# A change to a kernel

A Trainium2 kernel in Tile. Each change is traced through the code before it is run; then its result is given, and at the end why.

## The inputs

From the reference program:

~~~python
kernel_name = 'mk_gnn_ffn_d1_gnn_r8_7ced3d'
~~~

The reference program's inputs, by name, type and shape:

~~~text
x: float32 [12500, 256]
src: int32 [200000]
dst: int32 [200000]
L0_gnn_W1: float32 [256, 256]
L0_gnn_b1: float32 [256]
L0_gnn_W2: float32 [256, 256]
L0_gnn_b2: float32 [256]
L0_gnn_W3: float32 [256, 256]
L0_gnn_b3: float32 [256]
L0_ffn_attention_mask: float32 [8, 1, 1, 512]
L0_ffn_wr: float32 [256, 1]
L0_ffn_br: float32 [1]
L0_ffn_w1: float32 [256, 1024]
L0_ffn_b1: float32 [1024]
L0_ffn_w2: float32 [1024, 256]
L0_ffn_b2: float32 [256]
~~~

## The kernel

This version passes the check below. Parts that the changes do not touch are left out, as marked.

~~~python
import math
from contextlib import ExitStack
import concourse.bass as bass
import concourse.tile as tile
from concourse import mybir
from concourse._compat import with_exitstack
from concourse.bass import ds
F32 = mybir.dt.float32
BF16 = mybir.dt.bfloat16
I32 = mybir.dt.int32
AF = mybir.ActivationFunctionType
OP = mybir.AluOpType
AX = mybir.AxisListType
DVE = mybir.EngineType.DVE
P = 128
N = 12500
D = 256
E = 200000
H = 4 * D
NB = (N + P - 1) // P
TAIL = N - (NB - 1) * P
GT = 4
GE = GT * P
NT = (E + P - 1) // P
NG = (NT + GT - 1) // GT
TC = (NT + P - 1) // P
UG = (E + NB * (GE - 1)) // GE
UT = UG * GT
# ... lines 29 to 33 left out
GP = 8
GQ = (NG + GP - 1) // GP
GC = P // GP
# ... lines 37 to 39 left out
SC = 32
# ... lines 41 to 44 left out
HOT = NP * WB
PASSES = (3, NP, 2)
BUILT = (3, 1, 0)
# ... lines 48 to 50 left out
U = P // 2
CHUNKS = (128, 128, 24, 10, 6, 4) + 10 * (2,)
PAIRED = 5
# ... lines 54 to 65 left out
R = 16
KEPT = 88
YB = 9
PARTS = 3
# ... lines 70 to 89 left out
):
# ... lines 91 to 93 left out
    const = ctx.enter_context(tc.tile_pool(name="const", bufs=1))
    small = ctx.enter_context(tc.tile_pool(name="small", bufs=2))
    dram = ctx.enter_context(tc.tile_pool(name="dram", bufs=1, space=bass.MemoryType.DRAM))
    slots = dram.tile([P * UT, 2], I32, name="slots")
    counts = [dram.tile([NS, P, 2 * WB, HB * U], BF16, name=f"counts{p}") for p in range(NP)]
# ... lines 99 to 103 left out
    iota = const.tile([P, P], F32, name="iota")
    nc.gpsimd.iota(iota, pattern=[[1, P]], base=0, channel_multiplier=0, allow_small_or_imprecise_dtypes=True)
    iota_h = const.tile([P, P], BF16, name="iota_h")
    nc.vector.tensor_copy(iota_h, iota)
    iota_g = const.tile([P, P, GT], BF16, name="iota_g")
    nc.vector.tensor_copy(iota_g, iota[:, :, None].to_broadcast([P, P, GT]))
    col_less = const.tile([P, P], F32, name="col_less")
    nc.gpsimd.iota(col_less, pattern=[[1, P]], base=0, channel_multiplier=-1, allow_small_or_imprecise_dtypes=True)
    pcol = const.tile([P, 1], F32, name="pcol")
    nc.gpsimd.iota(pcol, pattern=[[0, 1]], base=0, channel_multiplier=1, allow_small_or_imprecise_dtypes=True)
    ident = const.tile([P, P], F32, name="ident")
    nc.vector.tensor_scalar(ident, col_less, 0.0, None, op0=OP.is_equal)
    before = const.tile([P, P], F32, name="before")
    nc.vector.tensor_scalar(before, col_less, 0.0, None, op0=OP.is_gt)
    ones = const.tile([P, P], F32, name="ones")
    nc.vector.memset(ones, 1.0)
    eps = const.tile([P, 1], F32, name="eps")
    nc.vector.memset(eps, EPS)
    mean = const.tile([P, NB], F32, name="mean")
    rstd = const.tile([P, NB], F32, name="rstd")
    weight = const.tile([P, NB], F32, name="weight")
    dis = const.tile([P, NB], F32, name="dis")
    of_graph = ExitStack()
    graph = of_graph.enter_context(tc.tile_pool(name="graph", bufs=1))
    idx = graph.tile([P, UT], I32, name="idx")
    lo = graph.tile([P, UT], BF16, name="lo")
    here = graph.tile([P, UG], F32, name="here")
    there = graph.tile([P, UG], F32, name="there")
    block_at = graph.tile([1, UG], I32, name="block_at")
    ring_at = graph.tile([1, NG], I32, name="ring_at")
    cnt = graph.tile([P, NB], F32, name="cnt")
    unruly = graph.tile([1, 1], I32, name="unruly")
    bad = const.tile([P, 9], F32, name="bad")
    nc.vector.memset(bad, 0.0)
    begin = graph.tile([P, HOT], I32, name="begin")
# ... lines 139 to 150 stand in the diff
    nc.vector.tensor_scalar(odd_i, prow, 1, None, op0=OP.bitwise_and)
    odd = graph.tile([P, 1], F32, name="odd")
    nc.vector.tensor_copy(odd, odd_i)
    odd_at = graph.tile([P, 1], F32, name="odd_at")
    nc.vector.tensor_scalar(odd_at, odd, float(NB), None, op0=OP.mult)
    own_half = graph.tile([P, P], F32, name="own_half")
    nc.vector.tensor_scalar(own_half, iota, float(U), None, op0=OP.is_ge)
    nc.vector.tensor_scalar(own_half, own_half, odd, None, op0=OP.is_equal)
    pair = graph.tile([P, U], F32, name="pair")
    half_row = graph.tile([P, 1], F32, name="half_row")
    nc.vector.tensor_tensor(half_row, pcol, odd, OP.subtract)
    nc.vector.tensor_scalar(half_row, half_row, 0.5, None, op0=OP.mult)
    nc.vector.tensor_scalar(pair, iota[:, :U], half_row, None, op0=OP.is_equal)
    layer_w = ((gw1, gb1), (gw2, gb2), (gw3, gb3))
    def layer_product(pool, i):
        wt = pool.tile([P, DC, D], F32, name="gw", bufs=1)
        nc.scalar.dma_start(wt, layer_w[i][0].rearrange("(c p) f -> p c f", p=P))
        return wt
    def on_all(pool, v, n, name):
        t = pool.tile([P, n], F32, name=name, bufs=1)
        nc.scalar.dma_start(t, rows(v, n))
        return t
    def groups():
        b = 0
        while b < NB:
            n = min(GB, NB - b)
            if b + n == NB and TAIL < P and n > 1:
                n -= 1
            yield b, n
            b += n
# ... lines 181 to 216 left out
    def in_lanes(steps):
        lanes = []
        steps = iter(steps)
        while True:
            lanes = [lane for lane in lanes if next(lane, "end") != "end"]
            lane = next(steps, None)
            if lane is not None:
                next(lane)
                lanes.append(lane)
            elif not lanes:
                break
    of_first = ExitStack()
    first_pool = of_first.enter_context(tc.tile_pool(name="first", bufs=2))
    x_all = first_pool.tile([P, NB + 1, D], F32, name="x_all", bufs=1)
    CC = (GQ + GC - 1) // GC
    first_of = first_pool.tile([P, CC], I32, name="first_of", bufs=1)
    nc.vector.memset(first_of, 0)
    with nc.allow_non_contiguous_dma(reason="one target of each group"):
# ... lines 235 to 245 left out
    dt = first_pool.tile([P, TC * P], F32, name="dt", bufs=1)
    sf = first_pool.tile([P, TC, P], F32, name="sf", bufs=1)
    high = first_pool.tile([P, GT, GQ * GP], BF16, name="high", bufs=1)
    digit = first_pool.tile([P, GT, GQ * GP], BF16, name="digit", bufs=1)
    nc.gpsimd.memset(high, -1.0)
# ... lines 251 to 258 left out
    nc.vector.tensor_scalar(own_group, iota[:, :GP], p_f[:, 0:1], None, op0=OP.is_equal)
    own_digit = first_pool.tile([P, 16], F32, name="own_digit", bufs=1)
    nc.vector.tensor_scalar(own_digit, iota[:, :16], p_f[:, 1:2], None, op0=OP.is_equal)
# ... lines 262 to 264 left out
    with ExitStack() as s:
        edges = s.enter_context(tc.tile_pool(name="tiles", bufs=1))
        psum = s.enter_context(tc.tile_pool(name="ps_tiles", bufs=2, space=bass.MemoryType.PSUM))
        nc.gpsimd.memset(lo, -1.0)
        of = []
        full = TC * P if E == TC * P * P else (TC - 1) * P
        for k, (v, fill) in enumerate(((dst, -1), (src, 0))):
            raw = edges.tile([P, TC, P], I32, name=f"raw{k}")
            if full < NT:
                nc.gpsimd.memset(raw[:, TC - 1, :], fill)
            nc.sync.dma_start(raw[:, : full // P, :], v[: full * P].rearrange("(c t e) -> t c e", t=P, e=P))
            more = E // P - full
            if more:
                nc.sync.dma_start(
                    raw[:more, TC - 1, :], v[full * P : (full + more) * P].rearrange("(t e) -> t e", e=P)
                )
            if ER:
                nc.sync.dma_start(
                    raw[more : more + 1, TC - 1, :ER], v[E - ER : E].rearrange("(t e) -> t e", t=1)
                )
            rawf = edges.tile([P, TC, P], F32, name=f"rawf{k}") if k == 0 else sf
            (nc.vector if k == 0 else nc.gpsimd).tensor_copy(rawf, raw)
            of.append(rawf)
        load_x(x_all)
        for c in range(0, TC, 4):
            n = min(4, TC - c)
# ... lines 291 to 296 left out
        di = edges.tile([P, TC * P], I32, name="di")
# ... lines 298 to 300 left out
        hi_i = edges.tile([P, NG * GT], I32, name="hi_i")
        nc.vector.memset(hi_i[:, NT:], -1)
        nc.vector.tensor_scalar(hi_i[:, :NT], li, 3, None, op0=OP.logical_shift_right)
        by_place = lambda t: t.rearrange("p (g j) -> p j g", j=GT)
        nc.vector.tensor_copy(high[:, :, :NG], by_place(hi_i))
        lo_i = edges.tile([P, NG * GT], I32, name="lo_i")
# ... lines 307 to 309 left out
        if ER:
            no = edges.tile([P, 1], F32, name="no")
            nc.vector.tensor_scalar(no, dt[:, NT - 1 : NT], 0.0, float(2 * P), op0=OP.min, op1=OP.mult)
            at = (NT - 1) % GT
            nc.vector.tensor_tensor(
                high[:, at, NG - 1 : NG], high[:, at, NG - 1 : NG], no, OP.add
# ... lines 316 to 326 left out
    for first in range(0, FROM_DVE, 26):
        end = min(first + 26, FROM_DVE)
        of_x.append((first, end, *first_stats(first_pool, x_all, first, end), OP.add))
    def last_stats():
# ... lines 331 to 337 left out
        of_x.append((FROM_DVE, NB, mv[:, :, 0], sd, OP.subtract))
    sq = graph.tile([P, NB], F32, name="sq")
# ... lines 340 to 342 left out
    with ExitStack() as s:
        hot = s.enter_context(tc.tile_pool(name="hot0", bufs=2))
        edges = s.enter_context(tc.tile_pool(name="count", bufs=1))
# ... lines 346 to 348 left out
        nc.vector.tensor_copy(iota_q, iota[:, :16, None].to_broadcast([P, 16, GP]))
# ... lines 350 to 352 left out
        for q0, q1 in ((0, half), (half, GQ)):
            n = q1 - q0
            for j in range(GT):
                of_q = lambda t: t[:, j, q0 * GP : q1 * GP].rearrange("p (q g) -> p q g", g=GP)[:, :, None, :]
                t_h = hot.tile([P, GQ - half, 16, GP], BF16, name="t_h")
                nc.vector.tensor_tensor(
                    t_h[:, :n], of_q(high).to_broadcast([P, n, 16, GP]),
                    iota_q[:, None, :, :].to_broadcast([P, n, 16, GP]), OP.is_equal,
                )
                t_d = hot.tile([P, GQ - half, GP, GP], BF16, name="t_d")
                nc.vector.tensor_tensor(
                    t_d[:, :n], of_q(digit).to_broadcast([P, n, GP, GP]),
                    iota_q[:, None, :GP, :].to_broadcast([P, n, GP, GP]), OP.is_equal,
                )
                for k in range(n):
                    q = q0 + k
                    nc.tensor.matmul(
# ... lines 370 to 372 left out
                        stop=(j == GT - 1 and (q % per_bank == per_bank - 1 or q == GQ - 1)),
# ... lines 374 to 376 left out
        per = edges.tile([P, CC, P], F32, name="per")
# ... lines 378 to 380 left out
        for c in range(CC):
            k0, n = c * GC, min(GC, GQ - c * GC)
            own = hot.tile([P, GC * GP, GP], F32, name="own_c", bufs=1)
            nc.vector.tensor_tensor(
                own[:, : n * GP, :], flat[:, k0 : k0 + n].rearrange("p k d g -> p (k d) g"),
                own_group[:, None, :].to_broadcast([P, n * GP, GP]), OP.mult,
            )
            of_c = hot.tile([P, GC, GP], F32, name="of_c")
            nc.vector.tensor_reduce(
                of_c[:, :n].rearrange("p k d -> p (k d)"), own[:, : n * GP, :], AX.X, OP.add
            )
            wide = hot.tile([P, GC, 16, GP], F32, name="wide")
            nc.vector.tensor_tensor(
                wide[:, :n], of_c[:, :n, None, :].to_broadcast([P, n, 16, GP]),
                own_digit[:, None, :, None].to_broadcast([P, n, 16, GP]), OP.mult,
# ... lines 396 to 401 left out
            nc.vector.tensor_copy(per[:, c, :], p_per[:, c, :])
        low = edges.tile([P, CC], I32, name="low")
        nc.vector.tensor_scalar(low, first_of, P - 1, None, op0=OP.bitwise_and)
        lowf = edges.tile([P, CC], F32, name="lowf")
        nc.vector.tensor_copy(lowf, low)
# ... lines 407 to 412 left out
        for g in range(CC):
            for k, op in ((0, OP.is_ge), (1, OP.is_lt)):
                at = edges.tile([P, NB], F32, name=f"at_b{g}{k}")
                nc.vector.tensor_scalar(at, iota[:, :NB], blkf[:, k, g : g + 1], None, op0=OP.is_equal)
                part = edges.tile([P, P], F32, name=f"part{g}{k}")
                nc.vector.tensor_scalar(part, iota, lowf[:, g : g + 1], None, op0=op)
                parts[g, k] = at, part
        pdeg = pairs_of.rearrange("p m k d g -> p (m k d g)")[:, :NB]
        for g in range(CC):
            for k in range(2):
                at, part = parts[g, k]
                nc.vector.tensor_tensor(part, part, per[:, g, :], OP.mult)
                nc.tensor.matmul(pdeg, part, at, start=(g == 0 and k == 0), stop=(g == CC - 1 and k == 1))
# ... lines 426 to 428 left out
    def group_starts(work, psum):
        p0 = psum.tile([P, NG], F32, name="p0")
        nc.tensor.matmul(p0, ones[0:1, :], dt[0:1, 0 : NG * GT : GT], start=True, stop=True)
# ... lines 432 to 436 left out
        nc.vector.tensor_scalar(block_at[:, :NG], b0, float(NB - 1), float(D), op0=OP.min, op1=OP.mult)
        slot_b = work.tile([1, NG], I32, name="slot_b")
        nc.vector.tensor_scalar(slot_b, b0, R - 1, None, op0=OP.bitwise_and)
        nc.vector.tensor_scalar(ring_at, slot_b, float(D), None, op0=OP.mult)
# ... lines 441 to 446 left out
        nc.vector.tensor_scalar(there[:, :NG], rf, pcol, None, op0=OP.is_gt)
        yield
        for c in range(0, TC, 4):
            n = min(4, TC - c)
# ... lines 451 to 458 left out
        far = work.tile([P, NG, GT], F32, name="far")
        nc.vector.tensor_tensor(
            far, dt[:, : NG * GT].rearrange("p (g t) -> p g t", t=GT),
            p0[:, :, None].to_broadcast([P, NG, GT]), OP.subtract,
# ... lines 463 to 465 left out
        nc.vector.scalar_tensor_tensor(farf, farf, -float(P - 1), farf, op0=OP.add, op1=OP.mult)
        if NT < NG * GT:
# ... lines 468 to 471 left out
        nc.vector.tensor_reduce(bad[:, 0:1], farf, AX.X, OP.max)
# ... lines 473 to 476 left out
        for e in sorted(set(ends)):
            if groups_done(e) < NG:
                nc.vector.memset(least[:, groups_done(e) : groups_done(e) + 1], float(e * P))
        nc.vector.tensor_tensor(least, p0[0:1, :], least, OP.is_lt)
        nc.vector.tensor_reduce(bad[0:1, 8:9], least, AX.X, OP.max)
        yield
        for k, h in enumerate(sorted(set(PASSES))):
            t = first_group(h * WB) * GT
            nc.vector.tensor_scalar(bad[:, 2 + k : 3 + k], dt[:, t - 1 : t], float(h * WB * P), None, op0=OP.is_ge)
        yield
    def sort_edges():
        with ExitStack() as s:
            edges = s.enter_context(tc.tile_pool(name="edges", bufs=1))
            hot = s.enter_context(tc.tile_pool(name="hot", bufs=2))
            work = s.enter_context(tc.tile_pool(name="work", bufs=2))
            slot = edges.tile([P, UT, 2], I32, name="slot")
# ... lines 493 to 514 left out
            if ER:
                sent = edges.tile([P, 1], F32, name="sent")
                nc.vector.tensor_scalar(sent, pcol, float(ER), float(2 * NB), op0=OP.is_ge, op1=OP.mult)
# ... lines 518 to 521 left out
            def one_hot(of, c, n, width, name):
                t = hot.tile([P, HC if name != "rank" else RC, width], BF16, name=f"oh_{name}")
                nc.vector.tensor_tensor(
                    t[:, :n, :],
                    of[:, c : c + n, None].to_broadcast([P, n, width]),
                    iota_h[:, None, :width].to_broadcast([P, n, width]),
                    OP.is_equal,
# ... lines 529 to 531 left out
            with tc.tile_pool(name="ps_deg", bufs=1, space=bass.MemoryType.PSUM) as psum:
# ... lines 533 to 543 left out
                nc.vector.tensor_scalar(n_i[:NB], pn[:NB], float(GE - 1), None, op0=OP.add)
# ... lines 545 to 550 left out
                nc.vector.tensor_scalar(base, pb, float(GE), None, op0=OP.mult)
# ... lines 552 to 556 left out
                nc.gpsimd.iota(past, pattern=[[1, UG]], base=0, channel_multiplier=0, allow_small_or_imprecise_dtypes=True)
# ... lines 558 to 560 left out
                nc.vector.tensor_scalar(block_at, pu, float(NB - 1), float(D), op0=OP.min, op1=OP.mult)
            nc.vector.memset(here, 1.0)
            nc.vector.memset(there, 0.0)
            psum = s.enter_context(tc.tile_pool(name="ps_sort", bufs=2, space=bass.MemoryType.PSUM))
            def rank(c, n, base, pos):
                oh = one_hot(hi, c, n, NB, "rank")
                pr = psum.tile([P, RC + 1, NB], F32, name="pr")
                nc.tensor.matmul(
                    pr[:, : n + 1, :], ones[0:1, :], base[:, None, :].to_broadcast([1, n + 1, NB]), start=True, stop=False
# ... lines 570 to 574 left out
                nc.scalar.copy(nxt, pr[0:1, n, :])
                own = hot.tile([P, RC, NB], F32, name="own")
                nc.vector.tensor_tensor(own[:, :n, :], pr[:, :n, :], oh[:, :n, :], OP.mult)
                nc.vector.tensor_reduce(pos, own[:, :n, :], AX.X, OP.add)
                return nxt
            scattered = []
            def scatter(c, n, pos):
                pi = hot.tile([P, 3, SC], I32, name="pi")
# ... lines 583 to 585 left out
                at = hot.tile([P, SC], I32, name="at")
                nc.vector.scalar_tensor_tensor(
                    at[:, :n], pi[:, 1, :n], float(UT), pi[:, 2, :n], op0=OP.mult, op1=OP.add
                )
                for j in range(n):
                    m = ER if c + j == EC else P
                    st = nc.gpsimd.indirect_dma_start(
                        out=slots,
                        out_offset=bass.IndirectOffsetOnAxis(ap=at[:m, j : j + 1], axis=0),
# ... lines 595 to 599 left out
                    scattered.append(st.ins.name)
            for c in range(0, NCOL, SC):
                n = min(SC, NCOL - c)
                pos = hot.tile([P, SC], F32, name="pos")
# ... lines 604 to 613 left out
    def begins(work, psum):
# ... lines 615 to 618 left out
        pa = psum.tile([P, HOT], F32, name="pa_b")
        nc.tensor.matmul(pa, before, cnt[:, :HOT], start=True, stop=False)
        nc.tensor.matmul(pa, total[:NB].to_broadcast([NB, P]), before[:NB, :HOT], start=False, stop=True)
        yield
        reach = work.tile([P, HOT], F32, name="reach")
        nc.vector.tensor_scalar(reach, pa, float(E - P * len(CHUNKS)), None, op0=OP.is_gt)
        nc.vector.tensor_reduce(bad[:, 4:5], reach, AX.X, OP.max)
        nc.vector.tensor_scalar(begin, pa, float(E - P * len(CHUNKS)), None, op0=OP.min)
        for c in range(1, len(CHUNKS)):
            nc.vector.tensor_scalar(more_at[:, c - 1 : c], begin[:, 0:1], float(c * P), None, op0=OP.add)
        yield
        cap = work.tile([P, HOT], F32, name="cap")
        nc.vector.memset(cap[:, 1:PAIRED], float(P))
        nc.vector.memset(cap[:, PAIRED:], float(U))
        have = work.tile([P, len(CHUNKS)], F32, name="have")
        for c, m in enumerate(CHUNKS):
            nc.vector.memset(have[:, c : c + 1], float(m))
        yield
        nc.vector.tensor_scalar(have, have, pcol, float(P), op0=OP.is_gt, op1=OP.mult)
        nc.vector.tensor_reduce(cap[:, 0:1], have, AX.X, OP.add)
        over = work.tile([P, HOT], F32, name="over")
        nc.vector.tensor_scalar(cap[:, 0:1], cap[:, 0:1], -1.0, None, op0=OP.add)
        nc.vector.tensor_tensor(over, cnt[:, :HOT], cap, OP.is_gt)
        nc.vector.tensor_reduce(bad[:, 5:6], over, AX.X, OP.max)
# ... lines 643 to 650 left out
    def sums_of(i, b, n, work, sums):
# ... lines 652 to 659 left out
        at = b % R if kind == "ring" else b
        nc.vector.tensor_tensor(own[:, :n, :], own[:, :n, :], t[:, at : at + n, :], OP.add)
        if kind == "ring" and at == 0:
# ... lines 663 to 666 left out
    def next_rows(i, b, n, pools, sums):
        work, turn, prod, w = pools
# ... lines 669 to 692 left out
        else:
            nc.scalar.copy(zt[:, :n], pt[:, :n])
# ... lines 695 to 709 left out
        nc.scalar.copy(parts[:, :n, 0, :], own[:, :n, :])
# ... lines 711 to 713 left out
        nc.scalar.copy(parts[:, :n, 1, :], rest[:, :n, :])
# ... lines 715 to 725 left out
    def first_table_beside(w, of):
        with ExitStack() as s:
            pools = (*after_pools(s, 3, 2), {"w": w})
            work = s.enter_context(tc.tile_pool(name="starts", bufs=1))
            psum = s.enter_context(tc.tile_pool(name="ps_starts", bufs=1, space=bass.MemoryType.PSUM))
            def steps():
                for k, (b, n) in enumerate(pairs(0)):
# ... lines 733 to 740 left out
    def last_rows(b, n, pools, sums, ffn_work, kept, kept_rows, ffns):
        work, turn, prod, w = pools
# ... lines 743 to 750 left out
        keep = kept is not None and b >= KEPT
        both = kept.tile([P, n, 2, D], F32, name=f"both{b}") if keep else ffn_work.tile([P, 2, 2, D], F32, name="both", bufs=3)
# ... lines 753 to 784 left out
        zt = kept.tile([P, DC, n, P], F32, name=f"zt{b}") if keep else ffn_work.tile([P, DC, 2, P], F32, name="zt", bufs=3)
        nc.scalar.copy(zt[:, :, :n, :], pt[:, :, :n, :])
        ffns.append((b, n, zt, both, keep))
        if keep:
            kept_rows[b] = n, both
        yield
    def ffn_rows(b, n, zt, both, keep, w, work, prod):
        ht = work.tile([P, HK, 2 * P], F32, name="ht")
        for k0 in range(0, HK, 2):
            ph = prod.tile([P, 2, 2 * P], F32, name="ph3", bufs=2)
            for k in range(k0, k0 + 2):
                for c in range(DC):
                    nc.tensor.matmul(
                        ph[:, k - k0, : n * P], w["1"][:, c, k * P : (k + 1) * P], zt[:, c, :n, :],
                        start=(c == 0), stop=(c == DC - 1),
                    )
                nc.scalar.activation(
                    ht[:, k, : n * P], ph[:, k - k0, : n * P], AF.Gelu_apprx_tanh, bias=w["b1"][:, k : k + 1]
                )
            yield
        py = prod.tile([P, 2, D], F32, name="py", bufs=1)
# ... lines 806 to 815 left out
        if not keep:
# ... lines 817 to 825 left out
    def sum_groups(i, g0, g1, last, to, msg, work, psum, beside=None):
        kind, t = to
        tf = t.rearrange("p b d -> p (b d)")
        for g in range(g0, g1):
            if (g - g0) % VG == 0:
                n = min(VG, g1 - g)
                row, most = (ring_at, R - 1) if kind == "ring" else (block_at, NB - 1)
                _, at = nc.values_load_multi_w_load_instructions(
# ... lines 834 to 836 left out
                    max_val=most * D,
                    skip_runtime_bounds_check_because="never negative, and held to the last block",
                )
            u = g * GT
            tiles = min(GT, last - u)
            m = []
            for j in range(tiles):
                m.append(msg.tile([P, PARTS * D], BF16, name="m"))
                nc.gpsimd.indirect_dma_start(
                    out=m[j],
                    out_offset=None,
                    in_=tables[i],
                    in_offset=bass.IndirectOffsetOnAxis(ap=idx[:, u + j : u + j + 1], axis=0),
                )
            oh = work.tile([P, P, GT], BF16, name="oh")
            nc.vector.tensor_tensor(oh, lo[:, None, u : u + GT].to_broadcast([P, P, GT]), iota_g, OP.is_equal)
            if (g - g0) % 2 == 0:
                pm2 = psum.tile([P, 2, D], F32, name="pm")
            pm = pm2[:, (g - g0) % 2, :]
            for j in range(tiles):
                for k in range(PARTS):
                    nc.tensor.matmul(
                        pm, oh[:, :, j], m[j][:, k * D : (k + 1) * D],
                        start=(j == 0 and k == 0), stop=(j == tiles - 1 and k == PARTS - 1),
                    )
                if beside is not None and j < tiles - 1:
                    beside(g, (g - g0 + (j + 1) / tiles) / (g1 - g0))
            b = at[(g - g0) % VG]
            under_way[0] = g
            for mask, o in ((here, 0), (there, D)):
                sums = tf[:, ds(b + o, D)]
                nc.vector.scalar_tensor_tensor(sums, pm, mask[:, g : g + 1], sums, op0=OP.mult, op1=OP.add)
            under_way[0] = g + 1
# ... lines 870 to 878 stand in the diff
        return [s.enter_context(p) for p in (
            tc.tile_pool(name="rows", bufs=5), tc.tile_pool(name="cols", bufs=2), tc.tile_pool(name="back", bufs=1),
            tc.tile_pool(name="ps_hot", bufs=1, space=bass.MemoryType.PSUM),
        )]
    def build_cost(p):
        cost = 0
        for w in range(p * WB, (p + 1) * WB):
            cost += 2 * (len(CHUNKS) if w == 0 else 1)
            cost += sum(CHUNKS) if w == 0 else P if w < PAIRED else U
        return cost
    def build_counts(p, turn, work, keep, hot, unit, ps_u):
        if True:
            def listed(w, c, m, keys):
                paired = w >= PAIRED
                raw = work.tile([P, P], I32, name="raw_l")
                at = begin[:m, w : w + 1] if c == 0 else more_at[:m, c - 1 : c]
                nc.gpsimd.indirect_dma_start(
                    out=raw[:m, :], out_offset=None, in_=edge_at,
                    in_offset=bass.IndirectOffsetOnAxis(ap=at, axis=1),
                )
                part = work.tile([P, 2, P], I32, name="part_l")
                nc.vector.tensor_scalar(part[:m, 0, :], raw[:m, :], P - 1, None, op0=OP.bitwise_and)
                nc.vector.tensor_scalar(part[:m, 1, :], raw[:m, :], 7, None, op0=OP.logical_shift_right)
                f = work.tile([P, 2, P], F32, name="f_l")
                valid = work.tile([P, P], F32, name="valid_l")
                if paired:
                    for k in range(2):
                        nc.vector.tensor_scalar(
                            valid[:, k * U : (k + 1) * U], iota[:, :U], deg_odd[:, k, w : w + 1], None, op0=OP.is_lt
                        )
                    half = lambda t: t[:, None, :U].to_broadcast([P, 2, U])
                    by = lambda t: t.rearrange("p (k s) -> p k s", k=2)
                    nc.vector.scalar_tensor_tensor(
                        by(f[:, 0, :]), half(part[:, 0, :]), 1.0, by(valid), op0=OP.add, op1=OP.mult
                    )
                    nc.vector.scalar_tensor_tensor(
                        by(f[:, 1, :]), half(part[:, 1, :]), odd_at, by(own_half), op0=OP.add, op1=OP.mult
                    )
                else:
                    limit = work.tile([P, 1], F32, name="limit_l")
                    nc.vector.tensor_scalar(limit, deg_of[:, w : w + 1], -float(c * P), None, op0=OP.add)
                    nc.vector.tensor_scalar(valid, iota, limit, None, op0=OP.is_lt)
                    nc.vector.scalar_tensor_tensor(
                        f[:m, 0, :], part[:m, 0, :], 1.0, valid[:m, :], op0=OP.add, op1=OP.mult
                    )
                    nc.vector.tensor_copy(f[:m, 1, :], part[:m, 1, :])
                pl = turn.tile([P, 2, P], F32, name="pt")
                n = U if paired else m
                by_node = pair if paired else ident
                for k in range(2):
                    nc.tensor.matmul(pl[:, k, :n], f[:m, k, :], by_node[:m, :n], start=True, stop=True)
                nc.vector.tensor_copy(keys, pl[:, :, :n])
            for w in range(p * WB, (p + 1) * WB):
# ... lines 932 to 973 stand in the diff
                        a.rearrange("p (c n) j -> p c (n j)", c=NS),
                    )
    def hot_pass(i, p, turn, dones, rows_p, cols_p, back, ps):
        if True:
            sums = [ps.tile([P, WB * P], F32, name=f"sum{h}") for h in range(2)]
            t_cols = {}
            def load(c):
                if c < NS:
                    t_cols[c] = cols_p.tile([P, 2 * WB, HB, U], BF16, name="t_cols")
                    nc.sync.dma_start(t_cols[c].rearrange("p u n j -> p u (n j)"), counts[p][c])
            load(0)
            for c in range(NS):
                load(c + 1)
                for n in range(HB):
                    t_row = rows_p.tile([P, PARTS * D], BF16, name="t_row")
                    b = c * HB + n
                    nc.sync.dma_start(t_row, tables[i][b * P : (b + 1) * P, :])
                    for h in range(2):
                        for part in range(PARTS):
                            f = part * D + h * P
                            nc.tensor.matmul(
                                sums[h], t_row[:, f : f + P], t_cols[c][:, :, n, :],
                                start=(b == 0 and part == 0), stop=(b == NB - 1 and part == PARTS - 1),
                            )
                        yield 2
            for h in range(2):
                turned = back.tile([P, WB * P], F32, name=f"turned{h}")
                nc.scalar.copy(turned, sums[h])
                sums[h] = turned
                yield 2
            for k in range(0, WB, 2):
                pk = turn.tile([P, 2, DC, P], F32, name="pt")
                for j in range(2):
                    for h in range(2):
                        nc.tensor.transpose(pk[:, j, h, :], sums[h][:, (k + j) * P : (k + j + 1) * P], ident)
                done = dones.tile([P, 2, D], F32, name="done")
                nc.vector.tensor_copy(done.rearrange("p n d -> p (n d)"), pk.rearrange("p n c d -> p (n c d)"))
                yield 2
                yield (p * WB + k, 2, ("whole", done))
    def sorted_check():
        with tc.tile_pool(name="order", bufs=1) as work:
            two = []
            full = (TC - 1) * P
            for k, fill in ((0, -1), (1, N)):
                t = work.tile([P, TC, P], I32, name=f"order{k}")
                nc.vector.memset(t[:, TC - 1, :], fill)
                v = dst[k:E]
                nc.sync.dma_start(t[:, : TC - 1, :], v[: full * P].rearrange("(c t e) -> t c e", t=P, e=P))
                left = E - k - full * P
                m = left // P
                nc.sync.dma_start(
                    t[:m, TC - 1, :], v[full * P : (full + m) * P].rearrange("(t e) -> t e", e=P)
                )
                if left > m * P:
                    nc.sync.dma_start(
                        t[m : m + 1, TC - 1, : left - m * P], v[(full + m) * P : E - k].rearrange("(t e) -> t e", t=1)
                    )
                two.append(t)
            down = work.tile([P, TC, P], F32, name="down")
            nc.vector.tensor_tensor(down, two[0], two[1], OP.is_gt)
            yield 4
            nc.vector.tensor_reduce(bad[:, 1:2], down.rearrange("p c e -> p (c e)"), AX.X, OP.max)
            yield 4
    def layer_pools(s, bufs):
        msg = s.enter_context(tc.tile_pool(name="msg", bufs=bufs))
        work = s.enter_context(tc.tile_pool(name="ohs", bufs=5))
        psum = s.enter_context(tc.tile_pool(name="ps_sum", bufs=2, space=bass.MemoryType.PSUM))
        return msg, work, psum
    def after_pools(s, bufs=1, banks=1):
        work = s.enter_context(tc.tile_pool(name="after", bufs=bufs))
        turn = s.enter_context(tc.tile_pool(name="ps_turn", bufs=banks, space=bass.MemoryType.PSUM))
        prod = s.enter_context(tc.tile_pool(name="ps_prod", bufs=banks, space=bass.MemoryType.PSUM))
        return work, turn, prod
    def ffn_pools(s):
        return s.enter_context(tc.tile_pool(name="ffn", bufs=1)), s.enter_context(
            tc.tile_pool(name="ps_ffn", bufs=1, space=bass.MemoryType.PSUM)
        )
    def layer_weights(s, i):
        pool = s.enter_context(tc.tile_pool(name=f"weights{i}", bufs=1))
        w = {"b": on_all(pool, layer_w[i][1], D, "gb")}
        if i < 2:
            w["w"] = layer_product(pool, i + 1)
        else:
            w["r"] = on_all(pool, wr, D, "wrt")
            w["b2"] = on_all(pool, b2, D, "b2t")
            w["1"] = pool.tile([P, DC, H], F32, name="w1t")
            nc.scalar.dma_start(w["1"], w1.rearrange("(c p) h -> p c h", p=P))
            w["2"] = pool.tile([P, HK, D], F32, name="w2t")
            nc.scalar.dma_start(w["2"], w2.rearrange("(c p) d -> p c d", p=P))
            w["b1"] = pool.tile([P, HK], F32, name="b1t")
            nc.scalar.dma_start(w["b1"], b1.rearrange("(c p) -> p c", p=P))
        return w
    def layer(i):
        hot_blocks = PASSES[i] * WB
        g_first = first_group(hot_blocks)
        waiting = [(groups_done(b + n), b, n, ("ring", ring)) for b, n in pairs(hot_blocks)]
        made = BUILT[i]
        before_now = sum(BUILT[:i])
        junk = (hot_blocks - R // 2, R // 2)
        lower[g_first] = max(lower.get(g_first, 0), junk[0])
        with ExitStack() as s:
            w = layer_weights(s, i)
            kept = s.enter_context(tc.tile_pool(name="kept", bufs=1)) if i == 2 else None
            of_ffn = ffn_pools(s) if i == 2 else None
            ffns = []
            ffn = []
            under_ffn = []
            kept_rows = {}
            h = ExitStack()
            dones = (s if i < 2 else h).enter_context(tc.tile_pool(name="dones", bufs=WB))
# ... lines 1084 to 1090 stand in the diff
                passes = list(range(PASSES[i]))
                ready = before_now
                side = sorted_check() if i == 1 else None
                while passes or builds:
                    b = p = None
                    b_cost = p_cost = 0
                    if builds:
                        k, b_cost = builds.pop(0)
                        b = build_counts(k, mine[1], *for_build)
                    if passes and passes[0] < ready:
                        k = passes.pop(0)
                        p_cost = pass_cost
                        p = hot_pass(i, k, mine[1], dones, *for_pass)
                    done_b = done_p = 0
                    while b is not None or p is not None:
                        if p is None or (b is not None and done_b * p_cost <= done_p * b_cost):
                            step = next(b, None)
                            if step is None:
                                b = None
                                ready += 1
                                continue
                            done_b += step
                            yield step
                        else:
                            step = next(p, None)
                            if step is None:
                                p = None
                            elif isinstance(step, tuple):
                                waiting.append((0, *step))
                            else:
                                done_p += step
# ... lines 1122 to 1125 left out
            cost = PASSES[i] * pass_cost + sum(build_cost(before_now + k) for k in range(made)) + (8 if i == 1 else 0)
# ... lines 1127 to 1131 left out
            def after(b, n, sums):
                return next_rows(i, b, n, mine, sums) if i < 2 else last_rows(b, n, mine, sums, of_ffn[0], kept, kept_rows, ffns)
            def go_on(g, most=1):
                for lane in list(lanes):
                    if next(lane, "end") == "end":
                        lanes.remove(lane)
                if len(lanes) < most:
                    ready = next((x for x in waiting if x[0] <= g), None)
                    if ready is not None:
                        waiting.remove(ready)
                        lanes.append(after(*ready[1:]))
                        next(lanes[-1])
            def ffn_on(all_of_them=False):
                if not ffn:
# ... lines 1146 to 1149 left out
                    ffn.append(ffn_rows(*k, w, *of_ffn))
                    under_ffn.append(k)
# ... lines 1152 to 1155 left out
            def beside(g, share):
# ... lines 1157 to 1162 left out
                while done < min(1.0, share / (0.88 if i < 2 else 0.55)) * cost:
                    step = next(it, None)
                    if step is None:
                        break
# ... lines 1167 to 1182 left out
            else:
# ... lines 1184 to 1186 left out
                with ExitStack() as t:
                    left = list(waiting)
                    h.close()
                    mine = (*after_pools(t, 2, 2), w)
                    in_lanes(after(b, n, of) for _, b, n, of in left)
    def ring_check(work):
        bound = work.tile([1, 2, NG], F32, name="bound")
        nc.gpsimd.memset(bound[:, 0, :], float(NB * D))
        nc.gpsimd.memset(bound[:, 1, :], -1.0)
        for g, b in upper.items():
            if b < NB:
                nc.gpsimd.memset(bound[:, 0, g : g + 1], float((b - 1) * D))
        for g, b in lower.items():
            nc.gpsimd.memset(bound[:, 1, g : g + 1], float(b * D))
        for k, op in enumerate((OP.is_gt, OP.is_lt)):
            nc.vector.tensor_tensor(bound[:, k, :], block_at[:, :NG], bound[:, k, :], op)
        nc.vector.tensor_reduce(bad[0:1, 7:8], bound.rearrange("p k g -> p (k g)"), AX.X, OP.max)
    def any_order():
        sort_edges()
        degrees_done()
        with ExitStack() as s:
            whole = s.enter_context(tc.tile_pool(name="whole", bufs=1)).tile([P, NB + 1, D], F32, name="acc")
            load_x(whole)
            with tc.tile_pool(name="first2", bufs=2) as work:
# ... lines 1211 to 1214 left out
            for i in range(3):
                with ExitStack() as t:
# ... lines 1217 to 1219 left out
                        sum_groups(i, 0, UG, UT, ("all", whole), *layer_pools(u, 12))
                    mine = (*after_pools(t, 1 if i == 2 else 2, 1 if i == 2 else 2), w)
                    if i == 2:
                        of_ffn = ffn_pools(t)
                        for b, n in pairs(0):
                            ffns = []
                            for _ in last_rows(b, n, mine, ("all", whole), of_ffn[0], None, None, ffns):
# ... lines 1227 to 1229 left out
                    else:
                        in_lanes(next_rows(i, b, n, mine, ("all", whole)) for b, n in pairs(0))
        choose_and_add(lambda: False, {}, list)
    def choose_and_add(beside, kept_rows, waiting):
        with ExitStack() as s:
            sel = s.enter_context(tc.tile_pool(name="sel", bufs=1))
            psum = s.enter_context(tc.tile_pool(name="ps_sel", bufs=1, space=bass.MemoryType.PSUM))
            work = s.enter_context(tc.tile_pool(name="add", bufs=YB))
# ... lines 1238 to 1246 left out
            in_hbm = list(ahead)
# ... lines 1248 to 1255 left out
            key = sel.tile([P, NB], I32, name="key")
            nc.vector.tensor_tensor(key, bits, sign, OP.bitwise_xor)
            half = sel.tile([P, 2, NB], I32, name="half")
            nc.vector.tensor_scalar(half[:, 0, :], key, 16, None, op0=OP.logical_shift_right)
            nc.vector.tensor_scalar(half[:, 1, :], key, 0xFFFF, None, op0=OP.bitwise_and)
# ... lines 1261 to 1264 left out
            if TAIL < P:
                valid = sel.tile([P, 1], F32, name="valid")
                nc.vector.tensor_scalar(valid, pcol, float(TAIL), None, op0=OP.is_lt)
# ... lines 1268 to 1271 left out
            def count(keys, than, op):
                hit = small.tile([P, NB], F32, name="hit")
                own = small.tile([P, 1], F32, name="own")
                nc.vector.tensor_scalar(hit, keys, than, None, op0=op, op1=OP.add, accum_out=own)
# ... lines 1276 to 1278 left out
            def kth(keys, k, name):
                cur = sel.tile([P, 1], F32, name=f"cur_{name}")
                nc.vector.memset(cur, 0.0)
                for bit in (12, 8, 4, 0):
                    own = small.tile([P, 15], F32, name="own15")
                    to = small.tile([P, 15], F32, name="to")
                    nc.vector.tensor_scalar(to, iota_1f[:, :15], float(1 << bit), cur, op0=OP.mult, op1=OP.add)
                    for j in range(15):
                        hit = small.tile([P, NB], F32, name="hit")
                        nc.vector.tensor_scalar(
                            hit, keys, to[:, j : j + 1], None, op0=OP.is_ge, op1=OP.add, accum_out=own[:, j : j + 1]
# ... lines 1290 to 1297 left out
                    nc.vector.scalar_tensor_tensor(cur, step, float(1 << bit), cur, op0=OP.mult, op1=OP.add)
# ... lines 1299 to 1304 left out
            nc.vector.tensor_scalar(iota_1f, iota[:, :16], 1.0, None, op0=OP.add)
            chi = kth(khi, float(KSEL), "hi")
            k_lo = left(float(KSEL), count(khi, chi, OP.is_gt), "k_lo")
            same = sel.tile([P, NB], F32, name="same")
            nc.vector.tensor_scalar(same, khi, chi, None, op0=OP.is_equal)
# ... lines 1310 to 1312 left out
            k_tie = left(k_lo, count(klo, clo, OP.is_gt), "k_tie")
            tie = sel.tile([P, NB], F32, name="tie")
            nc.vector.tensor_scalar(tie, klo, clo, None, op0=OP.is_equal)
# ... lines 1316 to 1321 left out
            nc.tensor.matmul(prior, n_tie[:NB].to_broadcast([NB, P]), before[:NB, :NB], start=False, stop=True)
# ... lines 1323 to 1325 left out
            for k, c in ((khi, chi), (klo, clo)):
                more = sel.tile([P, NB], F32, name="more")
                nc.vector.tensor_scalar(more, k, c, None, op0=OP.is_gt)
# ... lines 1329 to 1338 left out
            for k, (b, n) in enumerate(in_hbm):
# ... lines 1340 to 1350 left out
    with tc.tile_pool(name="ring", bufs=1) as of_ring:
# ... lines 1352 to 1355 left out
    with tc.tile_pool(name="flag", bufs=1) as work, tc.tile_pool(
        name="ps_flag", bufs=1, space=bass.MemoryType.PSUM
    ) as psum:
        any_bad = work.tile([P, 1], F32, name="any_bad")
        nc.vector.tensor_reduce(any_bad, bad, AX.X, OP.max)
        nc.vector.tensor_scalar(any_bad, any_bad, 0.0, None, op0=OP.is_gt)
# ... lines 1362 to 1374 left out
def kernel(**inputs):
# ... lines 1376 to 1380 left out
    for name in _INS:
# ... lines 1382 to 1385 left out
        args.append(nc.dram_tensor(f"in_{name}_dram", a.shape, mybir.dt.from_np(a.dtype), kind="ExternalInput").ap())
    args.append(nc.dram_tensor("out_0_dram", (N, D), F32, kind="ExternalOutput").ap())
# ... lines 1388 to 1391 left out
~~~

## The check

Each version is built for the chip and then run in the instruction-level simulator with its race detector on. The run must end, and the outputs must be finite and agree with the reference within bounds. A version can fail by a data race, a semaphore race, a deadlock, NaN or inf, wrong values, a read of memory that it has not written, or a refusal by the build. The simulator fills memory that was never written with NaN and refuses most reads of bytes that still belong to an earlier tile. Tile gives a tile its slot at its first write; tiles of one tag take their slots in the order in which the code first writes them, while other ready work may be reordered; a deadlock over slots is found when the kernel is built.

## Change 1, to the kernel above

~~~diff
--- before.py
+++ after.py
@@ -139,12 +139,12 @@
     more_at = graph.tile([P, len(CHUNKS) - 1], I32, name="more_at")
     deg_of = graph.tile([P, HOT], F32, name="deg_of")
     deg_odd = graph.tile([P, 2, HOT], F32, name="deg_odd")
-    iota_1 = graph.tile([P, P], BF16, name="iota_1")
-    nc.vector.tensor_scalar(iota_1, iota, 1.0, None, op0=OP.add)
-    iota_2 = graph.tile([P, 2 * NB], BF16, name="iota_2")
-    by_parity = iota_2.rearrange("p (n k) -> p n k", k=2)
-    nc.vector.tensor_copy(by_parity[:, :, 0], iota[:, :NB])
-    nc.vector.tensor_scalar(by_parity[:, :, 1], iota[:, :NB], float(NB), None, op0=OP.add)
+    iota_1 = graph.tile([P, P, GT], BF16, name="iota_1")
+    nc.vector.tensor_scalar(iota_1, iota[:, :, None].to_broadcast([P, P, GT]), 1.0, None, op0=OP.add)
+    iota_2 = graph.tile([P, 2 * NB, GT], BF16, name="iota_2")
+    by_parity = iota_2.rearrange("p (n k) g -> p n k g", k=2)
+    nc.vector.tensor_copy(by_parity[:, :, 0, :], iota[:, :NB, None].to_broadcast([P, NB, GT]))
+    nc.vector.tensor_scalar(by_parity[:, :, 1, :], by_parity[:, :, 0, :], float(NB), None, op0=OP.add)
     prow = graph.tile([P, 1], I32, name="prow")
     nc.vector.tensor_copy(prow, pcol)
     odd_i = graph.tile([P, 1], I32, name="odd_i")
@@ -870,9 +870,9 @@
             if beside is not None:
                 beside(g + 1, (g + 1 - g0) / (g1 - g0))
     edge_at = bass.AP(tensor=src.tensor, offset=src.offset, ap=[[E, 1], [1, E]])
-    def build_pools(s):
+    def build_pools(s, bufs):
         return [s.enter_context(p) for p in (
-            tc.tile_pool(name="list", bufs=2), tc.tile_pool(name="keys", bufs=2), tc.tile_pool(name="hots", bufs=6),
+            tc.tile_pool(name="list", bufs=2), tc.tile_pool(name="keys", bufs=2), tc.tile_pool(name="hots", bufs=bufs),
             tc.tile_pool(name="unit", bufs=2), tc.tile_pool(name="ps_unit", bufs=2, space=bass.MemoryType.PSUM),
         )]
     def pass_pools(s):
@@ -932,42 +932,49 @@
                 paired = w >= PAIRED
                 chunks = CHUNKS if w == 0 else (U if paired else P,)
                 first_col = [sum(chunks[:c]) for c in range(len(chunks))]
-                keys = keep.tile([P, 2, sum(chunks)], F32, name="keys0" if w == 0 else "keys", bufs=1 if w == 0 else 2)
+                keys = keep.tile([P, 2, sum(chunks)], BF16, name="keys0" if w == 0 else "keys", bufs=1 if w == 0 else 2)
                 for c, m in enumerate(chunks):
                     listed(w, c, P if paired else m, keys[:, :, first_col[c] : first_col[c] + m])
                     yield 2
-                width = 2 * NB if paired else NB
+                per = 2 if paired else 1
+                width = per * NB
+                values = iota_2 if paired else iota_g
                 for h in range(2):
                     a = unit.tile([P, NB, U], BF16, name="a")
-                    for j in range(0, U, 4):
-                        pa = ps_u.tile([P, NB, 4], F32, name="pa")
-                        most = 1
-                        for k in range(0, 4, width // NB):
-                            node = h * U + j + k
-                            col = node * NB // width
-                            cs = [c for c, m in enumerate(chunks) if col < m]
-                            most = max(most, len(cs))
-                            for c in cs:
-                                at = first_col[c] + col
-                                low = hot.tile([P, P], BF16, name="low_h")
-                                nc.vector.tensor_scalar(low, iota_1, keys[:, 0, at : at + 1], None, op0=OP.is_equal)
-                                high = hot.tile([P, 2 * NB], BF16, name="high_h")
-                                nc.vector.tensor_scalar(
-                                    high[:, :width], (iota_2 if paired else iota_h)[:, :width],
-                                    keys[:, 1, at : at + 1], None, op0=OP.is_equal,
+                    for j in range(0, U, GT * per):
+                        col = (h * U + j) // per
+                        places = []
+                        for c, m in enumerate(chunks):
+                            n = min(GT, m - col)
+                            if n <= 0:
+                                break
+                            at = first_col[c] + col
+                            key = lambda k, v: keys[:, k, None, at : at + n].to_broadcast([P, v, n])
+                            low = hot.tile([P, P, GT], BF16, name="low_h")
+                            nc.vector.tensor_tensor(low[:, :, :n], key(0, P), iota_1[:, :, :n], OP.is_equal)
+                            high = hot.tile([P, 2 * NB, GT], BF16, name="high_h")
+                            nc.vector.tensor_tensor(
+                                high[:, :width, :n], key(1, width), values[:, :width, :n], OP.is_equal
+                            )
+                            places.append((n, low, high))
+                            yield 0
+                        for k0 in range(0, GT, GT // per):
+                            pa = ps_u.tile([P, NB, 4], F32, name="pa")
+                            for k in range(k0, k0 + GT // per):
+                                mine = [(low, high) for n, low, high in places if k < n]
+                                for c, (low, high) in enumerate(mine):
+                                    nc.tensor.matmul(
+                                        pa[:, :, (k - k0) * per : (k - k0 + 1) * per], low[:, :, k], high[:, :width, k],
+                                        start=(c == 0), stop=(c == len(mine) - 1),
+                                    )
+                                    yield 1
+                            nc.scalar.copy(a[:, :, j + k0 * per : j + k0 * per + 4], pa)
+                            if len(places) > 2:
+                                top = hot.tile([P, 1], F32, name="top")
+                                nc.vector.tensor_reduce(top, pa.rearrange("p n j -> p (n j)"), AX.X, OP.max)
+                                nc.vector.scalar_tensor_tensor(
+                                    bad[:, 6:7], top, 255.0, bad[:, 6:7], op0=OP.is_gt, op1=OP.max
                                 )
-                                nc.tensor.matmul(
-                                    pa[:, :, k : k + width // NB], low, high[:, :width],
-                                    start=(c == 0), stop=(c == len(cs) - 1),
-                                )
-                                yield 1
-                        nc.scalar.copy(a[:, :, j : j + 4], pa)
-                        if most > 2:
-                            top = hot.tile([P, 1], F32, name="top")
-                            nc.vector.tensor_reduce(top, pa.rearrange("p n j -> p (n j)"), AX.X, OP.max)
-                            nc.vector.scalar_tensor_tensor(
-                                bad[:, 6:7], top, 255.0, bad[:, 6:7], op0=OP.is_gt, op1=OP.max
-                            )
                     nc.vector.tensor_tensor(a[:, w, :], a[:, w, :], ident[:, h * U : (h + 1) * U], OP.add)
                     nc.sync.dma_start(
                         counts[w // WB][:, :, w % WB * 2 + h, :].rearrange("c l x -> l c x"),
@@ -1084,7 +1091,7 @@
             mine = (*after_pools(h), w)
             pools = layer_pools(h, (30, 30, 20)[i])
             for_pass = pass_pools(h)
-            for_build = build_pools(h) if made else None
+            for_build = build_pools(h, (8, 2)[i]) if made else None
             pass_cost = 4 * NB + 4 + WB
             def all_parts():
                 builds = [(before_now + k, build_cost(before_now + k)) for k in range(made)]
~~~

### Trace

1. The hunks, in order.
- Hunk 1: `iota_1` grows from [P, P] to [P, P, GT] bf16 and `iota_2` from [P, 196] to [P, 196, GT] bf16, both in `graph`. The odd half of `iota_2` now reads the even half.
- Hunk 2: `build_pools` takes `bufs` for the pool `hots`, which had 6.
- Hunk 3: `keys` and `keys0` become BF16. The one-hots `low_h` and `high_h` gain a GT axis and are made by `tensor_tensor`, all chunks first, into `places`. The matmuls into `pa` (`ps_unit`, bufs 2) follow in a second loop.
- Hunk 4: `hots` gets 8 slots per tag in layer 0 and 2 in layer 1.

2. Constants. NB = ceil(12500/128) = 98, U = 64, GT = 4. CHUNKS has 6 + 10 = 16 entries: 128, 128, 24, 10, 6, 4, then ten of 2. BUILT = (3, 1, 0), so layer 0 builds p = 0, 1, 2, and block w = 0 falls in layer 0. Layer 1 builds p = 3. `(8, 2)[i]` is evaluated only when `made` is non-zero, so i = 2 never indexes the pair. WB is defined in lines left out.

3. Hunk 1, values and order. `iota_1` holds 1..128 and `iota_2` holds n at index 2n and n + 98 at index 2n + 1, at most 195. All are exact in bf16. The second `by_parity` write reads `by_parity[:, :, 0, :]`, which the `tensor_copy` just above writes on the same engine; it is a read after a write on one tile, which Tile tracks. Growth is 768 + 1176 bytes per partition.

4. Are the keys exact in bf16? `f[:, 0]` is (src & 127) + 1 times `valid`, at most 128. `f[:, 1]` is src >> 7, at most 97, plus `odd_at` = 98 when paired, at most 195. Integers up to 256 are exact. The writer `nc.vector.tensor_copy(keys, pl[:, :, :n])` reads PSUM and writes SBUF, so the narrow write does not land in PSUM. Every chunk's columns are written by `listed` before the `h` loop starts. The keys are now tensor operands and no longer pointer scalars. `low` and `high` have two SBUF inputs, both starting at partition 0.

5. How many tiles does `places` hold? Before the change each `low` and `high` was consumed by the matmul that followed it, so one pair was needed at a time. Now the loop `for c, m in enumerate(chunks)` writes one `low_h` tile and one `high_h` tile per chunk while `m - col > 0`.
- w = 0, h = 0, j = 0: col = 0; n = 4 for c = 0..5 and n = 2 for c = 6..15. No `break` occurs, so `places` has 16 entries.
- j = 4: col = 4; chunks 128, 128, 24, 10, 6 give n = 4, 4, 4, 4, 2; chunk 4 breaks. 5 entries.
- j = 8: n = 4, 4, 4, 2; 4 entries.
- j = 20: 3 entries. From j = 24 to j = 60 and for all of h = 1: 2 entries.
Only the first trip exceeds the 8 slots of layer 0.

6. Can 16 tiles pass through 8 slots on that trip? With per = 1, `range(0, GT, GT // per)` gives k0 = 0 only, so there is one `pa` tile, and k runs 0, 1, 2, 3 as the outer loop with chunks inside.
- k = 0 and k = 1: `mine` has all 16 pairs; 16 matmuls each, into `pa[:, :, 0:1]` and `pa[:, :, 1:2]`.
- k = 2 and k = 3: `mine` has the 6 pairs with n = 4.
Number the tiles low0..low15 in write order. Tiles of one tag are first written in that order, so low0..low7 take the 8 slots. low8 needs one of them released. A release waits on all readers: low0..low5 are last read at k = 3, low6 and low7 at k = 1.

7. Can a k = 1 matmul run before the k = 0 group ends, since ready work may be reordered? All 44 matmuls write the one tile `pa`, of 98 × 4 × 4 = 1568 bytes per partition, inside one 2 KiB bank. Column k covers elements k, k + 4, ... of that bank, interleaved with the other columns. Within column 1 the matmul for c = 6 accumulates after the one for c = 0, which carries `start=True`. The Trainium skill, "PSUM — Partial Sum Buffer", states that a starting matmul clears the written-bits of the whole bank on the quadrants it writes, so that an open group in that bank overwrites on its next matmul, with no error raised. The k = 1 start therefore belongs after (k = 0, c = 15), where the code puts it, and Tile orders same-bank TensorE writes in a tile by queue order. The Trainium skill, "TensorE: Matmul & The Clock Gate", states that matmuls start and end in program order; only weight loads are pulled ahead.

8. The cycle. (k = 0, c = 8) reads low8. low8 waits for a slot. The earliest slot to free is low6's, after (k = 1, c = 6). That matmul comes after (k = 0, c = 8) on `pa`. No matmul past (k = 0, c = 7) can issue, and the same holds for `high_h`. The `yield 0` after each pair only hands control to the loop in `all_parts`; it adds no reader of these tiles and frees no slot. This is a deadlock over slots, found at the build.

9. Layer 1 with 2 slots. For w ≥ 1 `chunks` has one entry, so `places` holds one pair per trip and 2 slots serve. The tag `top` is used only when `len(places) > 2`, which needs w = 0.

10. Indices on the single-chunk paths. Unpaired: col = 64h + j, last 124, `at + n` = 128, inside `keys`. `values` is `iota_g[:, :98, :n]`, which holds the column index repeated over GT. Paired: j steps by 8, col = (64h + j)/2, last 60, n = 4, inside 64. k0 = 0 and 2, each with its own `pa`; k writes columns (k − k0)·2 to +2, and the moving operand's order (n, parity) matches the output. The copy goes to `a[:, :, j + 2·k0 : +4]`, last 60..64. Each `pa` has all four columns written. These match the earlier mapping of node to column.

11. Space. The one-hots in `hots` had 6 × (256 + 392) bytes before padding, about 3.8 KiB per partition. Layer 0 now takes 8 × (1024 + 1568) bytes, about 20.3 KiB; layer 1 about 5 KiB. bf16 keys save under 2 KiB. The other pools' sizes depend on WB, NS, HB and lines left out, so the total cannot be formed.

12. Weighing. Values, indices and operands close in steps 3, 4, 9 and 10. The slot cycle of steps 6 to 8 arises on the first trip of w = 0 in layer 0 and does not depend on data. The growth of about 18 KiB in layer 0 could bring a refusal for space, but the printed lines do not show it. If the k groups were interleaved, step 7 would give wrong counts on a chip. The forecast is a deadlock over the `low_h` and `high_h` slots, reported when the kernel is built.

Verdict before the run: it deadlocks (chance of passing: 7 in 100).

### Result

The version deadlocked.

~~~text
DeadlockException: Deadlock detected!
Tile t_row_7307 (needed by I-7308, InstDMACopy from kernel.py::997) is waiting for a slot of tag 't_row' (without tag= or offset=, a tile's tag is its name) of pool 'rows' (bufs=5); all of that tag's slots are held by t_row_7128, t_row_7152, t_row_7196, t_row_7234, t_row_7263.
Tile low_h_2953 (needed by I-2954, InstTensorTensor from kernel.py::954) is waiting for a slot of tag 'low_h' (without tag= or offset=, a tile's tag is its name) of pool 'hots' (bufs=8); all of that tag's slots are held by low_h_2921, low_h_2925, low_h_2929, low_h_2933, low_h_2937, low_h_2941, low_h_2945, low_h_2949.
Tile high_h_2955 (needed by I-2956, InstTensorTensor from kernel.py::956) is waiting for a slot of tag 'high_h' (without tag= or offset=, a tile's tag is its name) of pool 'hots' (bufs=8); all of that tag's slots are held by high_h_2923, high_h_2927, high_h_2931, high_h_2935, high_h_2939, high_h_2943, high_h_2947, high_h_2951.
Tile keys_6278 (needed by I-6296, InstTensorCopy from kernel.py::930) is waiting for a slot of tag 'keys' (without tag= or offset=, a tile's tag is its name) of pool 'keys' (bufs=2); all of that tag's slots are held by keys_4705, keys_5503.
Tile f_l_9661 (needed by I-9665, InstTensorScalarPtr from kernel.py::911) is waiting for a slot of tag 'f_l' (without tag= or offset=, a tile's tag is its name) of pool 'list' (bufs=2); all of that tag's slots are held by f_l_7108, f_l_8762.
Tile part_l_11457 (needed by I-11458, InstTensorScalarPtr from kernel.py::900) is waiting for a slot of tag 'part_l' (without tag= or offset=, a tile's tag is its name) of pool 'list' (bufs=2); all of that tag's slots are held by part_l_10558, part_l_9658.
Tile valid_l_11461 (needed by I-11462, InstTensorScalarPtr from kernel.py::906) is waiting for a slot of tag 'valid_l' (without tag= or offset=, a tile's tag is its name) of pool 'list' (bufs=2); all of that tag's slots are held by valid_l_10562, valid_l_9662.
[cut]
~~~

## Trying a fix

Steps 5 to 8 found it: low_h_2953 and high_h_2955 are low8 and high8, with 8 earlier tiles holding `bufs=8`. The message is cut. A repair must finish each chunk's reads early; chunk-outer order permits this, with one start per `pa` bank.

~~~diff
--- before.py
+++ after.py
@@ -944,9 +944,7 @@
                     for j in range(0, U, GT * per):
                         col = (h * U + j) // per
-                        places = []
-                        for c, m in enumerate(chunks):
-                            n = min(GT, m - col)
-                            if n <= 0:
-                                break
+                        ns = [min(GT, m - col) for m in chunks if m > col]
+                        pas = [ps_u.tile([P, NB, 4], F32, name="pa") for _ in range(per)]
+                        for c, n in enumerate(ns):
                             at = first_col[c] + col
                             key = lambda k, v: keys[:, k, None, at : at + n].to_broadcast([P, v, n])
@@ -957,18 +955,16 @@
                                 high[:, :width, :n], key(1, width), values[:, :width, :n], OP.is_equal
                             )
-                            places.append((n, low, high))
                             yield 0
-                        for k0 in range(0, GT, GT // per):
-                            pa = ps_u.tile([P, NB, 4], F32, name="pa")
-                            for k in range(k0, k0 + GT // per):
-                                mine = [(low, high) for n, low, high in places if k < n]
-                                for c, (low, high) in enumerate(mine):
-                                    nc.tensor.matmul(
-                                        pa[:, :, (k - k0) * per : (k - k0 + 1) * per], low[:, :, k], high[:, :width, k],
-                                        start=(c == 0), stop=(c == len(mine) - 1),
-                                    )
-                                    yield 1
-                            nc.scalar.copy(a[:, :, j + k0 * per : j + k0 * per + 4], pa)
-                            if len(places) > 2:
+                            for k in range(n):
+                                q, r = divmod(k, GT // per)
+                                nc.tensor.matmul(
+                                    pas[q][:, :, r * per : (r + 1) * per], low[:, :, k], high[:, :width, k],
+                                    start=(c == 0 and r == 0),
+                                    stop=(c == len(ns) - 1 and (k == n - 1 or r == GT // per - 1)),
+                                )
+                                yield 1
+                        for q, pa in enumerate(pas):
+                            nc.scalar.copy(a[:, :, j + 4 * q : j + 4 * q + 4], pa)
+                            if len(ns) > 2:
                                 top = hot.tile([P, 1], F32, name="top")
                                 nc.vector.tensor_reduce(top, pa.rearrange("p n j -> p (n j)"), AX.X, OP.max)
~~~

Each pair is read by at most four matmuls before the next pair is written, so 8 slots, or 2 in layer 1, suffice. The first matmul of each `pa` clears its bank; the other columns, all covered by chunk 0, overwrite and then accumulate. Paired trips hold two `pa` tiles in two slots. The risks are the checker's view of one start over interleaved columns, and the space total, which cannot be formed from printed lines. Chance of passing: 84 in 100.

The patched version passed the check.

The run confirms that the patch builds and the check passes, in simulation only, not on a chip. It cures the slot cycle and keeps the GT-wide one-hots, the BF16 keys and the 8 and 2 slots; it gives up making all chunks' pairs before the first matmul. "A repair must finish each chunk's reads early" is false: 16 slots per tag, space allowing, would also break the cycle. "The first matmul of each `pa` clears its bank" holds for the written-bits only; the data stay until a matmul overwrites them.

## Why change 1 failed

The rule comes from the code and the check's terms: a slot frees only after its tile's last reader, so at least one held tile must have a last reader that is not ordered behind a reader of the tile that waits. Before the change each `low` and `high` was consumed by the very next matmul, which protected these lines whatever the number of chunks.

On a chip. The build stops while the instructions are being ordered, so no program exists and nothing reaches a chip.

The trace in hindsight. Steps 5 to 8 decided it. One figure in step 11 is false: in layer 0 the bf16 keys save 1280 bytes on `keys0` (2 × 320 columns) and 1024 bytes on the two `keys` slots (2 × 128 columns each), 2304 bytes per partition, which is over 2 KiB. The 18 KiB of step 12 is the growth before that saving; the net is about 16 KiB. Neither figure bears on the verdict. The counts recompute: 16, 5 and 4 entries at j = 0, 4 and 8; 44 matmuls; 1568 bytes for `pa`. The message agrees with step 7, since no slot was freed by a k = 1 matmul moved ahead, and with the ninth tile of step 8. The patched version keeps `(8, 2)[i]` and the grown tiles, so its pass bears out the 2 slots of step 9 and settles the space doubt of steps 11 and 12: the pools fit. It also computes with the values and indices of steps 3, 4 and 10. The other tags in the printed part of the message, `t_row`, `keys`, `f_l`, `part_l` and `valid_l`, keep their `bufs` in the patched version, which builds, so their waits are not a second fault.

To carry over. When a change makes all producer tiles of a tag first and moves their consumers into a later loop, count the tiles live on the largest trip against that tag's `bufs`. Then check whether the last reader of every held tile is ordered behind a reader of the tile that waits for a slot.
